# A change to a kernel

A Trainium2 kernel in raw Bass. Each change is traced through the code before it is run; then its result is given, and at the end why.

## The inputs

From the reference program:

~~~python
kernel_name = 'mk_seq_preln_d1_jaxref_r4_b929b8'
~~~

The reference program's inputs, by name, type and shape:

~~~text
L0_attn_x: float32 [4, 2048, 256]
L0_attn_W_in: float32 [1024, 256]
L0_attn_conv_w: float32 [512, 1, 4]
L0_attn_conv_b: float32 [512]
L0_attn_W_x: float32 [33, 512]
L0_attn_W_dt: float32 [512, 1]
L0_attn_b_dt: float32 [512]
L0_attn_A_log: float32 [16]
L0_attn_D: float32 [512]
L0_attn_W_out: float32 [256, 512]
L0_ffn_w1_w: float32 [1024, 256]
L0_ffn_w1_s: float32 [1024]
L0_ffn_w2_w: float32 [1024, 256]
L0_ffn_w2_s: float32 [1024]
L0_ffn_h1_w: float32 [1024, 1024]
L0_ffn_h1_s: float32 [1024]
L0_ffn_h2_w: float32 [1024, 1024]
L0_ffn_h2_s: float32 [1024]
L0_ffn_w3_w: float32 [256, 1024]
L0_ffn_w3_s: float32 [256]
~~~

## The kernel

This version passes the check below. Parts that the changes do not touch are left out, as marked.

~~~python
from contextlib import ExitStack
import concourse.bass as bass
from concourse import mybir
F32 = mybir.dt.float32
F32R = mybir.dt.float32r
I32 = mybir.dt.int32
ALU = mybir.AluOpType
ACT = mybir.ActivationFunctionType
P = 128
EPS = 1e-5
LOW = -40.0
HIGH = 40.0
T = 256
NT = T // P
TB = 512
NTB = TB // P
def program(nc, x, w_in, conv_w, conv_b, w_x, w_dt, b_dt, a_log, d_skip, w_out,
            w1, s1, w2, s2, h1, t1, h2, t2, w3, s3, x1_dram, out):
    BATCH, SEQ, DIM = x.shape
    DI = w_out.shape[0]
    TAPS = conv_w.shape[-1]
    NS = a_log.shape[0]
    HID = w1.shape[1]
    KD, ET, KH = DIM // P, DI // P, HID // P
    CHUNKS = BATCH * SEQ // T
    PER_SEQ = SEQ // T
    CB = BATCH * SEQ // TB
    HALO = TAPS - 1
# ... lines 29 to 31 left out
    ROW_B, ROW_C, ROW_DT = 0, 32, 64
# ... lines 33 to 37 left out
    with ExitStack() as ctx:
        def sb(name, shape, dt=F32, where=ctx):
            return where.enter_context(nc.sbuf_tensor(name, shape, dt))
        def sem(name):
            return ctx.enter_context(nc.semaphore(name))
        ident = sb("ident", [P, P])
# ... lines 44 to 51 left out
        a_only = ctx.enter_context(ExitStack())
        w_in_sb = sb("w_in_sb", [P, KD, 2 * DI], where=a_only)
        w_x_sb = sb("w_x_sb", [P, ET, P], where=a_only)
        w_out_sb = sb("w_out_sb", [P, ET, DIM], where=a_only)
        conv_w_sb = sb("conv_w_sb", [P, ET, TAPS], where=a_only)
        conv_b_sb = sb("conv_b_sb", [P, ET], where=a_only)
        w_dt_sb = sb("w_dt_sb", [P, ET], where=a_only)
        b_dt_sb = sb("b_dt_sb", [P, ET], where=a_only)
        d_sb = sb("d_sb", [P, ET], where=a_only)
        neg_a = sb("neg_a", [P, NS], where=a_only)
        conv_diag = sb("conv_diag", [P, ET, TAPS, P], where=a_only)
        d_diag = sb("d_diag", [P, ET, P], where=a_only)
        keep = sb("keep", [P, CHUNKS + 1], where=a_only)
        keep_next = sb("keep_next", [P, 2], where=a_only)
        x_sb = sb("x_sb", [P, 2, NT, DIM], where=a_only)
        bn = sb("bn", [P, NT, 6], where=a_only)
        mv = sb("mv", [P, NT, 2], where=a_only)
        log_var = sb("log_var", [P, NT], where=a_only)
        rstd = sb("rstd", [P, NT], where=a_only)
        xn = sb("xn", [P, NT, DIM], where=a_only)
        xnT = sb("xnT", [P, KD, T], where=a_only)
        xp = sb("xp", [P, ET, HALO + T], where=a_only)
        sig = sb("sig", [P, ET, T], where=a_only)
# ... lines 75 to 92 stand in the diff
        low_found = sb("low_found", [P, 1], I32, where=a_only)
        not_exact = sb("not_exact", [P, 1], where=a_only)
        ones = sb("ones", [P, 1], where=a_only)
        a_only.close()
        xb = sb("xb", [P, 2, NTB, DIM])
# ... lines 98 to 101 left out
        xn_b = sb("xn_b", [P, NTB, DIM])
        silu_b = sb("silu_b", [P, 2, TB])
        prod_b = sb("prod_b", [P, NTB, DIM])
        out_sb = sb("out_sb", [P, 2, NTB, DIM])
# ... lines 106 to 108 left out
        high = {name: sb(f"{name}_high", shape, F32R) for name, shape in row_shapes.items()}
        low = {name: sb(f"{name}_low", shape, F32R) for name, shape in row_shapes.items()}
# ... lines 111 to 120 stand in the diff
        setup = sem("setup")
        a_ready = sem("a_ready")
# ... lines 123 to 125 left out
        stats_ready = sem("stats_ready")
        logvar_done = sem("logvar_done")
# ... lines 128 to 134 stand in the diff
        zmin_ready = sem("zmin_ready")
        soft_step = sem("soft_step")
        dt_ready = sem("dt_ready")
        u_ready = sem("u_ready")
        decay_ready = sem("decay_ready")
        ub_ready = sem("ub_ready")
        scan_done = sem("scan_done")
        carry_ready = sem("carry_ready")
# ... lines 143 to 153 stand in the diff
        def after(eng, s, value):
# ... lines 155 to 213 stand in the diff
            act.wait_ge(step, base + 2)
            nc.scalar.activation(dst, dst, ACT.Exp, scale=-1.0).then_inc(step, 1)
        RING = 6
# ... lines 217 to 219 left out
        J_OUT = J_H2 + KH
# ... lines 221 to 260 left out
        def on_flag(eng, pass_b):
            eng.wait_ge(flag_ready, 1)
            value = eng.value_load(flag[0:1, 0:1])
# ... lines 264 to 283 left out
        def _(sp):
            sp.dma_start(w_in_sb[:], w_in.rearrange("(k p) n -> p k n", p=P)).then_inc(weights_in, 16)
            sp.dma_start(conv_w_sb[:], conv_w.rearrange("(e p) o k -> p e (o k)", p=P)).then_inc(weights_in, 16)
            for dst, src in ((conv_b_sb, conv_b), (w_dt_sb, w_dt), (b_dt_sb, b_dt), (d_sb, d_skip)):
                sp.dma_start(dst[:], src).then_inc(weights_in, 16)
            sp.dma_start(neg_a[:], a_log.rearrange("(o n) -> o n", o=1).to_broadcast([P, NS])).then_inc(weights_in, 16)
            sp.dma_start(w_out_sb[:], w_out.rearrange("(k p) n -> p k n", p=P)).then_inc(weights_in, 16)
            sp.wait_ge(setup, 6)
            w_x_rows = w_x.rearrange("(k p) n -> p k n", p=P)
            sp.dma_start(w_x_sb[:, :, ROW_B:ROW_B + NS], w_x_rows[:, :, 0:NS]).then_inc(weights_in, 16)
            sp.dma_start(w_x_sb[:, :, ROW_C:ROW_C + NS], w_x_rows[:, :, NS:2 * NS]).then_inc(weights_in, 16)
            with nc.allow_non_contiguous_dma(reason="the one column of dt, once"):
                sp.dma_start(w_x_sb[:, :, ROW_DT:ROW_DT + 1], w_x_rows[:, :, 2 * NS:]).then_inc(weights_in, 16)
            def both(first, first_value, second, second_value):
                values = [v if isinstance(v, int) else sp.snap(v) for v in (first_value, second_value)]
                sp.wait_ge(setup, 6)
                after(sp, first, values[0])
                after(sp, second, values[1])
            def load_x(c, par):
                both(xn_ready, c - 1, x_in, 16 * c)
                sp.dma_start(x_sb[:, par:par + 1], x_rows[:, bass.ds(c, 1)]).then_inc(x_in, 16)
            def load_res(c, par):
                both(x1_ready, c - 1, xres_in, 16 * c)
                sp.dma_start(x_res[:, par:par + 1], x_rows[:, bass.ds(c, 1)]).then_inc(xres_in, 16)
            def store_x1(c, par):
                both(x1_ready, c + 1, x1_out, 16 * c)
                sp.dma_start(x1_rows[:, bass.ds(c, 1)], x1_sb[:, par:par + 1]).then_inc(x1_out, 16)
            load_x(0, 0)
            load_x(1, 1)
            load_res(0, 0)
            load_res(1, 1)
            for dst, src in ((full["w1"], w1), (full["w2"], w2), (full["h1"], h1), (full["h2"], h2), (full["w3"], w3)):
                sp.dma_start(dst[:], src.rearrange("(k p) n -> p k n", p=P)).then_inc(mlp_weights_in, 16)
            for k, s in enumerate((s1, s2, t1, t2)):
                sp.dma_start(scales[:, k], s).then_inc(mlp_weights_in, 16)
            sp.dma_start(s3_row[:], s3.rearrange("(o n) -> o n", o=1).to_broadcast([P, DIM])).then_inc(mlp_weights_in, 16)
            load_x(2, 0)
            load_x(3, 1)
# ... lines 322 to 330 stand in the diff
            for c in (CHUNKS - 2, CHUNKS - 1):
                store_x1(c, c % 2)
            sp.wait_ge(x1_out, 16 * CHUNKS)
            sp.wait_ge(carry_ready, NS * CHUNKS)
# ... lines 335 to 337 left out
            def body(c, par, more):
                if more:
                    load_b(c + 1, 1 - par)
                both(out_ready, c + 1, out_stored, 16 * c)
                sp.dma_start(out_rows[:, bass.ds(c, 1)], out_sb[:, par:par + 1]).then_inc(out_stored, 16)
            def pass_b(exact):
                load_b(0, 0)
                bodies_b(sp, body)
# ... lines 346 to 348 left out
        def _(pool):
            nc.gpsimd.memset(w_x_sb[:], 0.0).then_inc(setup, 1)
            nc.gpsimd.memset(ident[:], 1.0).then_inc(setup, 1)
# ... lines 352 to 354 left out
            nc.gpsimd.memset(xp[:], 0.0).then_inc(setup, 1)
            pool.wait_ge(setup, 6)
            nc.gpsimd.affine_select(out=ident[:], in_=ident[:], compare_op=ALU.is_equal, fill=0.0, base=0,
                                    pattern=[[-1, P]], channel_multiplier=1).then_inc(setup, 1)
# ... lines 359 to 365 stand in the diff
                pool.wait_ge(u_ready, c + 1)
                pool.wait_ge(keep_ready, c + 1)
                def carry_out(n):
                    pool.wait_ge(scan_done, NS * c + n + 1)
                    nc.gpsimd.tensor_tensor(carry[:, n, :], h[:, n % 2, :, T - 1],
# ... lines 371 to 377 stand in the diff
                                            ALU.mult).then_inc(ub_ready, 1)
                    if n >= 1:
# ... lines 380 to 386 stand in the diff
                    nc.gpsimd.tensor_copy(rounded["h2"][:], full["h2"][:]).then_inc(rounded_pool, 1)
            on_flag(pool, pass_b)
        @block.scalar
        def _(act):
            nc.scalar.preload_act_table_set("natural_log_exp_and_others")
            act.wait_ge(weights_in, 16 * 11)
            nc.scalar.activation(neg_a[:], neg_a[:], ACT.Exp).then_inc(a_ready, 1)
            act.wait_ge(diag_ready, 1)
            act.wait_ge(setup, 8)
            def after_setup(s, value):
                value = value if isinstance(value, int) else act.snap(value)
                act.wait_ge(setup, 8)
# ... lines 399 to 451 stand in the diff
                nc.scalar.activation(keep_next[:, par:par + 1], keep[:, bass.ds(c + 1, 1)], ACT.Copy).then_inc(keep_ready, 1)
                for n in range(NS):
# ... lines 454 to 464 stand in the diff
                nc.scalar.activation(log_var_b[:], mv_b[:, :, 1], ACT.Ln, bias=eps[:, 0:1]).then_inc(logvar_b_done, 1)
                act.wait_ge(logvar_b_done, c + 1)
                nc.scalar.activation(rstd_b[:], log_var_b[:], ACT.Exp, scale=-0.5).then_inc(rstd_b_ready, 1)
            def take(job, dst, func, scale, done):
                bank, place, of_bank = job
                act.wait_ge(ring_full, place + 1)
                nc.scalar.activation(dst, ring[bank], func, scale=scale).then_inc(ring_taken[bank], 1)
                act.wait_ge(ring_taken[bank], of_bank + 1)
                act.sem_inc(done, 1)
            def take_wide(job, row, slot, func, scale):
                after(act, rows_split, row - WIDE + 1)
                take(job, wide[:, slot], func, scale, wide_ready)
            def turned_rows(c, par, exact):
                for d in range(KD):
                    if exact:
                        take_wide(turn_job(c, d), split_turn(c, d), wide_turn_slot(par, d), ACT.Copy, 1.0)
                    else:
                        take(turn_job(c, d), whole["xnT_b"][:, d], ACT.Copy, 1.0, xnT_b_ready)
            def high_gated(c, par, o):
                row = split_job(c, o)
                act.wait_ge(wide_ready, row + 1)
                nc.scalar.activation(high["act1"][:, o], wide[:, wide_slot(par, o)], ACT.Copy).then_inc(high_ready, 1)
            def pass_b(exact):
                def body(c, par, more):
                    for o in range(KH):
                        if not exact:
                            after(act, gated_ready, KH * c + o - 1)
                        elif o >= 2:
                            act.wait_ge(wide_ready, split_job(c, o - 2) + 1)
                        take(ring_job(c, J_L1 + 2 * o), silu_b[:, o % 2], ACT.Silu, scales[:, 0, o:o + 1], silu_b_ready)
                        if exact and o >= 1:
                            high_gated(c, par, o - 1)
                    if exact:
                        high_gated(c, par, KH - 1)
                    if more:
                        rstd_of(c + 1)
                    for o in range(KH):
                        if exact:
                            take_wide(ring_job(c, J_H1 + o), split_job(c, S_H1 + o), wide_slot(par, S_H1 + o), ACT.Gelu, scales[:, 2, o:o + 1])
                        else:
                            take(ring_job(c, J_H1 + o), whole["act2"][:, o], ACT.Gelu, scales[:, 2, o:o + 1], hidden1_ready)
                    if more:
                        turned_rows(c + 1, 1 - par, exact)
                    for o in range(KH):
                        if exact:
                            slot = wide_slot(par, S_H2 + o - (0 if more else KD))
                            take_wide(ring_job(c, J_H2 + o), split_job(c, S_H2 + o), slot, ACT.Gelu, scales[:, 3, o:o + 1])
                        else:
                            take(ring_job(c, J_H2 + o), whole["act1"][:, o], ACT.Gelu, scales[:, 3, o:o + 1], hidden2_ready)
                if exact:
                    nc.scalar.activation(rounded["w3"][:], full["w3"][:], ACT.Copy).then_inc(rounded_act, 1)
                rstd_of(0)
                turned_rows(0, 0, exact)
                bodies_b(act, body)
            on_flag(act, pass_b)
        @block.vector
        def _(dve):
# ... lines 522 to 524 left out
            nc.vector.tensor_scalar(neg_a[:], neg_a[:], -1.0, None, ALU.mult)
            for e in range(ET):
                for k in range(TAPS):
# ... lines 528 to 535 stand in the diff
                    last.then_inc(bn_done, 1)
                    dve.wait_ge(setup, 8)
                    dve.wait_ge(bn_done, c + 1)
# ... lines 539 to 587 stand in the diff
                    dve.wait_ge(ub_ready, NS * c + n + 1)
                    for q in range(NT):
# ... lines 590 to 602 stand in the diff
                                                       op0=ALU.mult, op1=ALU.add).then_inc(y_added[q], 1)
                recur(0)
                for n in range(NS):
                    if n + 1 < NS:
# ... lines 607 to 609 left out
                    if isinstance(c, int) and c == 0 and n >= 2:
                        look_at_weights(2 * (n - 2))
                        look_at_weights(2 * (n - 2) + 1)
            pieces = [full[name][:].rearrange("p k n -> p (k n)")[:, at:at + PIECE].bitcast(I32)
                      for name, shape in mlp_shapes.items() for at in range(0, shape[1] * shape[2], PIECE)]
            assert len(pieces) + 2 <= 2 * NS - 2 and len(pieces) + 3 == FLAG_STEPS
            def look_at_weights(step):
# ... lines 617 to 627 left out
                elif step == last_or + 1:
                    nc.vector.tensor_scalar(low_bits, low_bits, LOW_MASK, None, ALU.bitwise_and).then_inc(flag_step, 1)
                elif step == last_or + 2:
# ... lines 631 to 637 stand in the diff
            def stats_b(c, par):
# ... lines 639 to 647 left out
            def normalize_b(c, par):
                dve.wait_ge(rstd_b_ready, c + 1)
                for q in range(NTB):
                    last = nc.vector.tensor_scalar(xn_b[:, q], xb[:, par, q], mv_b[:, q, 0:1], rstd_b[:, q:q + 1],
                                                   ALU.subtract, ALU.mult)
                last.then_inc(xn_b_ready, 1)
            def gate(c, par, o, exact):
                bank, place, of_bank = ring_job(c, J_L1 + 2 * o + 1)
                dve.wait_ge(silu_b_ready, KH * c + o + 1)
                dve.wait_ge(ring_full, place + 1)
                if exact:
                    row = split_job(c, o)
                    after(dve, rows_split, row - WIDE + 1)
                    dst = wide[:, wide_slot(par, o)]
                else:
                    dst = whole["act1"][:, o]
                nc.vector.scalar_tensor_tensor(out=dst, in0=ring[bank], scalar=scales[:, 1, o:o + 1], in1=silu_b[:, o % 2],
                                               op0=ALU.mult, op1=ALU.mult).then_inc(ring_taken[bank], 1)
                dve.wait_ge(ring_taken[bank], of_bank + 1)
                dve.sem_inc(wide_ready if exact else gated_ready, 1)
            def take_high(row, slot, dst):
                dve.wait_ge(wide_ready, row + 1)
                nc.vector.tensor_copy(dst, wide[:, slot]).then_inc(high_ready, 1)
            def take_low(row, slot, high_part, dst):
                dve.wait_ge(high_ready, row + 1)
                nc.vector.tensor_tensor(dst, wide[:, slot], high_part.bitcast(F32), ALU.subtract).then_inc(rows_split, 1)
# ... lines 674 to 681 left out
            def pass_b(exact):
                def body(c, par, more):
                    if more:
                        stats_b(c + 1, 1 - par)
                    for o in range(KH):
                        gate(c, par, o, exact)
                        if exact and o >= 1:
                            low_gated(c, par, o - 1)
                    if exact:
                        low_gated(c, par, KH - 1)
                    if more:
                        normalize_b(c + 1, 1 - par)
                    if exact:
                        for o in range(KH):
                            split("act2", o, split_job(c, S_H1 + o), wide_slot(par, S_H1 + o))
                        if more:
                            split_turned(c + 1, 1 - par)
                        for o in range(KH):
                            split("act1", o, split_job(c, S_H2 + o), wide_slot(par, S_H2 + o - (0 if more else KD)))
                    for j in range(NTB // 2):
                        bank, place, of_bank = ring_job(c, J_OUT + j)
                        dve.wait_ge(ring_full, place + 1)
                        nc.vector.tensor_tensor(prod_b[:, 2 * j:2 * j + 2], ring[bank].rearrange("p (n d) -> p n d", n=2),
                                                s3_row[:].rearrange("p (o d) -> p o d", o=1).to_broadcast([P, 2, DIM]),
                                                ALU.mult).then_inc(ring_taken[bank], 1)
                        dve.wait_ge(ring_taken[bank], of_bank + 1)
                    after(dve, out_stored, 16 * (c - 1))
                    nc.vector.tensor_tensor(out_sb[:, par], prod_b[:], xb[:, par], ALU.add).then_inc(out_ready, 1)
# ... lines 710 to 716 left out
                bodies_b(dve, body)
            on_flag(dve, pass_b)
        @block.tensor
        def _(pe):
            pe.wait_ge(weights_in, 16 * 11)
            pe.wait_ge(setup, 8)
# ... lines 723 to 789 stand in the diff
                    for q in range(NT):
                        after(pe, y_added[q], NS * c + n)
                        for e in range(ET):
                            last = nc.tensor.transpose(turned[q][:, e * P:(e + 1) * P], h[:, n % 2, e, q * P:(q + 1) * P], ident[:])
                        last.then_inc(turn_full[q], 1)
                    between(n)
                    if n % 2 == 0:
                        k = n // 2 + 2
                        if k < PAIRS:
                            pair_rows(c, par, k)
                        elif more:
                            pair_rows(c + 1, 1 - par, k - PAIRS)
# ... lines 802 to 808 stand in the diff
            pe.wait_ge(mlp_weights_in, 16 * 10)
            def free(job):
                bank, place, of_bank = job
                after(pe, ring_taken[bank], of_bank)
                return ring[bank]
            def turn_rows(c):
                pe.wait_ge(xn_b_ready, c + 1)
                for d in range(KD):
                    bank = free(turn_job(c, d))
                    for q in range(NTB):
                        last = nc.tensor.transpose(bank[:, q * P:(q + 1) * P], xn_b[:, q, d * P:(d + 1) * P], ident[:])
                    last.then_inc(ring_full, 1)
            def pass_b(exact):
# ... lines 822 to 830 left out
                def layer(c, job0, weights, rows, first_split, rows_ready):
                    first = RING // 2
# ... lines 833 to 845 left out
                def body(c, par, more):
                    if exact:
                        pe.wait_ge(rows_split, split_turn(c, KD - 1) + 1)
                    else:
                        pe.wait_ge(xnT_b_ready, KD * (c + 1))
                    parts = parts_of("xnT_b")
                    for o in range(KH):
                        for j, weights in enumerate((weights_of("w1"), weights_of("w2"))):
                            bank = free(ring_job(c, J_L1 + 2 * o + j))
                            for d in range(KD):
                                for i, part in enumerate(parts):
                                    last = nc.tensor.matmul(bank, weights[:, d, o * P:(o + 1) * P], part[:, d],
                                                            start=(d + i == 0), stop=(d == KD - 1 and i == len(parts) - 1))
                            last.then_inc(ring_full, 1)
                    layer(c, J_H1, weights_of("h1"), "act1", 0, gated_ready)
                    if more:
                        turn_rows(c + 1)
                    if exact and isinstance(c, int) and c == 0:
                        pe.wait_ge(rounded_pool, 1)
                        pe.wait_ge(rounded_act, 1)
                    layer(c, J_H2, weights_of("h2"), "act2", S_H1, hidden1_ready)
                    banks_of = [free(ring_job(c, J_OUT + j)) for j in range(NTB // 2)]
                    parts = parts_of("act1")
                    w3_of = weights_of("w3")
                    for half in range(2):
                        for k in range(KH):
                            if half == 0:
                                wait_row(c, k, S_H2, hidden2_ready)
                            for j, bank in enumerate(banks_of):
                                q = 2 * j + half
                                for i, part in enumerate(parts):
                                    last = nc.tensor.matmul(bank[:, half * DIM:(half + 1) * DIM], part[:, k, q * P:(q + 1) * P], w3_of[:, k],
                                                            start=(k + i == 0), stop=(k == KH - 1 and i == len(parts) - 1))
                                if half == 1 and k == KH - 1:
                                    last.then_inc(ring_full, 1)
# ... lines 881 to 911 left out
~~~

## The check

Each version is built for the chip and then run in the instruction-level simulator with its race detector on. The run must end, and the outputs must be finite and agree with the reference within bounds. A version can fail by a data race, a semaphore race, a deadlock, NaN or inf, wrong values, a read of memory that it has not written, or a refusal by the build. The simulator fills memory that was never written with NaN and refuses most reads of bytes that still belong to an earlier tile. The race detector takes semaphore waits and drains, with what follows from them, as order. Queue order serves between TensorE's matmuls and transposes, except in the row-tile case below; on another engine it does not order a compute instruction's write after an earlier compute instruction's read, whatever the distance. It also counts as data races, when nothing orders them, two engines on one PSUM bank and 32-partition quadrant, reads included; two matmuls from different row tiles of one tiling mode into one bank and quadrant; and two Pool instructions in which different Q7 cores both read or both write the same 16 partitions, the cores being counted from each operand's start partition. A wait on an engine's compute instruction covers its earlier compute instructions. Most reads of SBUF or PSUM bytes last written under another tensor's name are refused, padding included.

## Change 1, to the kernel above

~~~diff
--- before.py
+++ after.py
@@ -75,18 +75,19 @@
         xc = sb("xc", [P, ET, T], where=a_only)
         ssm = sb("ssm", [P, 2, T], where=a_only)
         c_tok = sb("c_tok", [P, 2, NT, NS], where=a_only)
-        z = sb("z", [P, ET, T], where=a_only)
-        soft = sb("soft", [P, ET, T], where=a_only)
         dt = sb("dt", [P, 2, ET, T], where=a_only)
         u = sb("u", [P, 2, ET, T], where=a_only)
         b_row = sb("b_row", [P, 2, 2, T], where=a_only)
         ub = sb("ub", [P, 2, ET, T], where=a_only)
+        decay = sb("decay", [P, 2, ET, T], where=a_only)
         h = sb("h", [P, 2, ET, T], where=a_only)
         carry = sb("carry", [P, NS, ET], where=a_only)
         acc = sb("acc", [P, 2, NT, DI], where=a_only)
         gsig = sb("gsig", [P, NT, DI], where=a_only)
         g = sb("g", [P, NT, DI], where=a_only)
         gT = gsig[:].rearrange("p n d -> p (n d)").rearrange("p (e t) -> p e t", t=T)
+        z = g[:].rearrange("p n d -> p (n d)").rearrange("p (e t) -> p e t", t=T)
+        soft = sig
         low_bits = gsig[:].rearrange("p n d -> p (n d)").bitcast(I32)
         x_res = sb("x_res", [P, 2, NT, DIM], where=a_only)
         x1_sb = sb("x1_sb", [P, 2, NT, DIM], where=a_only)
@@ -111,10 +112,10 @@
         WIDE = 4
         wide = sb("wide", [P, WIDE, TB])
         banks = ctx.enter_context(nc.psum_tensor("banks", [P, 8, 512], F32))
-        decay = [banks[:, 2 * s:2 * s + 2, :].rearrange("p b t -> p (b t)").rearrange("p (e t) -> p e t", t=T) for s in range(2)]
-        turned = [banks[:, 4 + n, :] for n in range(NT)]
-        front_bank = banks[:, 6, :]
-        post_bank = banks[:, 7, :]
+        turned = [banks[:, n, :] for n in range(NT)]
+        front_banks = [banks[:, 2 + n, :] for n in range(2)]
+        post_banks = [banks[:, 4 + n, :] for n in range(3)]
+        pair_bank = banks[:, 7, :]
         ring = [banks[:, n, :] for n in range(6)]
         weights_in = sem("weights_in")
         mlp_weights_in = sem("mlp_weights_in")
@@ -128,7 +129,7 @@
         rstd_ready = sem("rstd_ready")
         xn_ready = sem("xn_ready")
         front_full = sem("front_full")
-        front_taken = sem("front_taken")
+        front_taken = {eng: sem(f"front_taken_{eng}") for eng in ("act", "dve")}
         halo_ready = sem("halo_ready")
         silu_step = sem("silu_step")
         xc_ready = sem("xc_ready")
@@ -143,11 +144,14 @@
         keep_ready = sem("keep_ready")
         turn_full = [sem(f"turn_full{n}") for n in range(NT)]
         y_added = [sem(f"y_added{n}") for n in range(NT)]
+        pair_full = sem("pair_full")
+        pair_taken = sem("pair_taken")
         gm_ready = sem("gm_ready")
         gate_step = sem("gate_step")
         g_ready = sem("g_ready")
-        post_full = sem("post_full")
-        post_taken = sem("post_taken")
+        g_turned = sem("g_turned")
+        gT_ready = sem("gT_ready")
+        y_out_full = sem("y_out_full")
         xres_in = sem("xres_in")
         x1_ready = sem("x1_ready")
         x1_out = sem("x1_out")
@@ -155,59 +159,49 @@
             if not (isinstance(value, int) and value <= 0):
                 eng.wait_ge(s, value)
         FJ = 10
-        F_XN, F_XP, F_CONV, F_SSM, F_C, F_DT, F_ACC = 0, 1, 3, 5, 6, 7, 8
-        PE_FRONT = {2: 0, 3: 1, 4: 2, 5: 3, 6: 4, 9: 5, 10: 6, 11: 7, 12: 8, 14: 9}
-        PE_POST = {5: 0, 7: 1, 9: 2}
-        PJ = 3
+        F_XN, F_XP, F_CONV, F_SSM, F_DT, F_C, F_ACC = 0, 1, 3, 5, 6, 7, 8
+        TAKER = {k: "dve" if k in (F_CONV, F_CONV + 1, F_DT) else "act" for k in range(FJ)}
+        PE_FRONT = {0: [F_XP], 1: [F_XP + 1], 2: [F_CONV], 3: [F_CONV + 1], 7: [F_SSM], 8: [F_DT], 9: [F_C], 10: [F_ACC], 11: [F_ACC + 1]}
+        PE_LN = 13
         PAIRS = NS // 2
+        def front_bank(k):
+            return front_banks[k % 2]
         def front_job(c, k):
             return FJ * c + k
-        def post_bank_order(post, more):
-            order = []
-            for n in range(NS):
-                if post and n in PE_POST:
-                    order.append(("p", PE_POST[n]))
-                if n % 2 == 0 and (more or n // 2 + 2 < PAIRS):
-                    order.append(("b", n // 2 + 2))
-            return {job: at for at, job in enumerate(order)}
-        LONG, SHORT = PAIRS + PJ, PAIRS
-        def post_bank_base(c):
-            return 2 if isinstance(c, int) and c == 0 else 2 + SHORT + LONG * (c - 1)
-        def post_bank_job(c, job):
-            first, last = (isinstance(c, int) and c == n for n in (0, CHUNKS - 1))
-            return post_bank_base(c) + post_bank_order(not first, not last)[job]
-        def pair_job(c, k):
-            if k >= 2:
-                return post_bank_job(c, ("b", k))
-            if isinstance(c, int) and c == 0:
-                return k
-            return post_bank_job(c - 1, ("b", PAIRS + k))
-        def post_job(c, j):
-            if isinstance(c, int) and c == CHUNKS - 1:
-                return post_bank_base(c) + LONG - 2 + j
-            return post_bank_job(c + 1, ("p", j))
-        def bodies(front, scan, post, start, eng):
-            def body(c, par, has_front, has_post):
+        def wait_taken(eng, c, k):
+            c, k = c + k // FJ, k % FJ
+            taker = TAKER[k]
+            before = sum(TAKER[i] == taker for i in range(k))
+            each = sum(t == taker for t in TAKER.values())
+            after(eng, front_taken[taker], each * c + before + 1 if not (isinstance(c, int) and c < 0) else 0)
+        def bodies(norm, front, scan, post, start, eng):
+            def body(c, par, has_norm, has_front, has_post):
                 def between(n):
                     if has_post:
                         post(c - 1, 1 - par, n)
                     if has_front:
                         front(c + 1, 1 - par, n)
+                    if has_norm:
+                        norm(c + 2, par, n)
                 scan(c, par, between, has_front)
             for n in range(NS):
+                norm(0, 0, n)
+            for n in range(NS):
                 front(0, 0, n)
+            for n in range(NS):
+                norm(1, 1, n)
             start()
-            body(0, 0, True, False)
-            body(1, 1, True, True)
+            body(0, 0, True, True, False)
+            body(1, 1, True, True, True)
             with eng.Fori(1, CHUNKS // 2 - 1) as pair:
-                body(2 * pair, 0, True, True)
-                body(2 * pair + 1, 1, True, True)
-            body(CHUNKS - 2, 0, True, True)
-            body(CHUNKS - 1, 1, False, True)
+                body(2 * pair, 0, True, True, True)
+                body(2 * pair + 1, 1, True, True, True)
+            body(CHUNKS - 2, 0, False, True, True)
+            body(CHUNKS - 1, 1, False, False, True)
             for n in range(NS):
                 post(CHUNKS - 1, 1, n)
         def sigmoid(dst, src, ready, value, step, base, act):
-            act.wait_ge(ready, value)
+            after(act, ready, value)
             nc.scalar.activation(dst, src, ACT.Exp, scale=-1.0).then_inc(step, 1)
             act.wait_ge(step, base + 1)
             nc.scalar.activation(dst, dst, ACT.Ln, bias=1.0).then_inc(step, 1)
@@ -322,9 +316,9 @@
             with sp.Fori(1, CHUNKS // 2 - 1) as pair:
                 for k in range(2):
                     c = 2 * pair + k
+                    load_x(c + 2, k)
                     store_x1(c - 2, k)
                     load_res(c, k)
-                    load_x(c + 2, k)
             for c in (CHUNKS - 2, CHUNKS - 1):
                 store_x1(c - 2, c % 2)
                 load_res(c, c % 2)
@@ -359,7 +353,7 @@
             nc.gpsimd.memset(keep[:, 0:CHUNKS:PER_SEQ], 0.0).then_inc(setup, 1)
             pool.wait_ge(setup, 8)
             def front(c, par, n):
-                if n == NS - 1:
+                if n == 13:
                     pool.wait_ge(dt_ready, c + 1)
                     nc.gpsimd.tensor_tensor(u[:, par], dt[:, par], xc[:], ALU.mult).then_inc(u_ready, 1)
             def scan(c, par, between, more):
@@ -371,7 +365,7 @@
                                             keep_next[:, par:par + 1].to_broadcast([P, ET]), ALU.mult).then_inc(carry_ready, 1)
                 for n in range(NS):
                     if n % 2 == 0:
-                        pool.wait_ge(post_taken, pair_job(c, n // 2) + 1)
+                        pool.wait_ge(pair_taken, PAIRS * c + n // 2 + 1)
                     after(pool, scan_done, NS * c + n - 1)
                     nc.gpsimd.tensor_tensor(ub[:, n % 2], u[:, par],
                                             b_row[:, (n // 2) % 2, n % 2:n % 2 + 1, :].to_broadcast([P, ET, T]),
@@ -380,7 +374,7 @@
                         carry_out(n - 1)
                     between(n)
                 carry_out(NS - 1)
-            bodies(front, scan, lambda c, par, n: None, lambda: None, pool)
+            bodies(lambda c, par, n: None, front, scan, lambda c, par, n: None, lambda: None, pool)
             pool.wait_ge(mlp_weights_in, 16 * 10)
             def pass_b(exact):
                 if exact:
@@ -399,53 +393,55 @@
                 after(act, s, value)
             def take_front(c, k, dst, src):
                 act.wait_ge(front_full, front_job(c, k) + 1)
-                nc.scalar.activation(dst, src, ACT.Copy).then_inc(front_taken, 1)
+                nc.scalar.activation(dst, src, ACT.Copy).then_inc(front_taken["act"], 1)
             def take_acc(c, par, q):
                 after(act, gm_ready, c - 1)
-                take_front(c, F_ACC + q, acc[:, par, q], front_bank)
+                take_front(c, F_ACC + q, acc[:, par, q], front_bank(F_ACC + q))
             def take_pair(c, k):
-                act.wait_ge(post_full, pair_job(c, k) + 1)
+                act.wait_ge(pair_full, PAIRS * c + k + 1)
                 after(act, ub_ready, NS * c + 2 * k - 2)
-                nc.scalar.activation(b_row[:, k % 2], post_bank.rearrange("p (n t) -> p n t", n=2), ACT.Copy).then_inc(post_taken, 1)
-            def front(c, par, n):
-                if n == 2:
+                nc.scalar.activation(b_row[:, k % 2], pair_bank.rearrange("p (n t) -> p n t", n=2), ACT.Copy).then_inc(pair_taken, 1)
+            def norm(c, par, n):
+                if n == 12:
                     act.wait_ge(stats_ready, c + 1)
                     nc.scalar.activation(log_var[:], mv[:, :, 1], ACT.Ln, bias=eps[:, 0:1]).then_inc(logvar_done, 1)
                     act.wait_ge(logvar_done, c + 1)
                     nc.scalar.activation(rstd[:], log_var[:], ACT.Exp, scale=-0.5).then_inc(rstd_ready, 1)
-                if n == 4:
-                    take_front(c, F_XN, xnT[:].rearrange("p k t -> p (k t)"), front_bank)
-                if n == 5:
+            def front(c, par, n):
+                if n == 0:
+                    take_front(c, F_XN, xnT[:].rearrange("p k t -> p (k t)"), front_bank(F_XN))
+                if n == 3:
                     act.wait_ge(front_full, front_job(c, F_XP) + 1)
                     goes_on = keep[:, 0:1] if isinstance(c, int) and c == 0 else keep_next[:, 1 - par:2 - par]
                     after(act, keep_ready, c)
                     nc.scalar.activation(xp[:, :, 0:HALO], xp[:, :, T:T + HALO], ACT.Copy,
                                          scale=goes_on).then_inc(halo_ready, 1)
                     act.wait_ge(halo_ready, c + 1)
-                if n in (5, 7):
-                    j = (n - 5) // 2
-                    take_front(c, F_XP + j, xp[:, 2 * j:2 * j + 2, HALO:], front_bank.rearrange("p (e t) -> p e t", e=2))
-                if n == 9:
-                    sigmoid(sig[:], xc[:], front_taken, front_job(c, F_CONV) + 2, silu_step, 3 * c, act)
+                if n in (3, 4):
+                    j = n - 3
+                    take_front(c, F_XP + j, xp[:, 2 * j:2 * j + 2, HALO:], front_bank(F_XP + j).rearrange("p (e t) -> p e t", e=2))
+                if n == 7:
+                    sigmoid(sig[:], xc[:], front_taken["dve"], 3 * c + 2, silu_step, 3 * c, act)
+                if n == 10:
+                    take_front(c, F_SSM, ssm[:, par], front_bank(F_SSM)[:, 0:T])
                 if n == 11:
-                    take_front(c, F_SSM, ssm[:, par], front_bank[:, 0:T])
-                if n == 12:
-                    take_front(c, F_C, c_tok[:, par], front_bank[:, 0:NT * P].rearrange("p (n r) -> p n r", n=NT)[:, :, ROW_C:ROW_C + NS])
-                if n == 14:
                     act.wait_ge(zmin_ready, c + 1)
                     nc.scalar.activation(soft[:], soft[:], ACT.Exp).then_inc(soft_step, 1)
                     act.wait_ge(soft_step, 2 * c + 1)
                     nc.scalar.activation(soft[:], soft[:], ACT.Ln, bias=1.0).then_inc(soft_step, 1)
+                if n == 13:
+                    take_front(c, F_C, c_tok[:, par], front_bank(F_C)[:, 0:NT * P].rearrange("p (n r) -> p n r", n=NT)[:, :, ROW_C:ROW_C + NS])
+                if n in (14, 15):
+                    take_acc(c, par, n - 14)
                 if n == 15:
-                    take_acc(c, par, 0)
                     take_pair(c, 0)
             def post(c, par, n):
-                if n == 3:
+                if n == 5:
                     sigmoid(gsig[:], g[:], gm_ready, c + 1, gate_step, 3 * c, act)
-                if n in (7, 9):
-                    j = (n - 7) // 2
-                    act.wait_ge(post_full, post_job(c, j) + 1)
-                    nc.scalar.activation(gT[:, 2 * j:2 * j + 2], post_bank.rearrange("p (e t) -> p e t", e=2), ACT.Copy).then_inc(post_taken, 1)
+                if n in (8, 9):
+                    j = n - 8
+                    act.wait_ge(g_turned, 2 * c + j + 1)
+                    nc.scalar.activation(gT[:, 2 * j:2 * j + 2], post_banks[j].rearrange("p (e t) -> p e t", e=2), ACT.Copy).then_inc(gT_ready, 1)
             def scan(c, par, between, more):
                 act.wait_ge(dt_ready, c + 1)
                 after_setup(carry_ready, NS * (c - 1))
@@ -454,11 +450,9 @@
                     if n % 2 == 1:
                         take_pair(c, (n + 1) // 2) if n < NS - 1 else None
                     after(act, scan_done, NS * c + n - 1)
-                    nc.scalar.activation(decay[n % 2], dt[:, par], ACT.Exp, scale=neg_a[:, n:n + 1]).then_inc(decay_ready, 1)
-                    if n == 1:
-                        take_acc(c, par, 1)
+                    nc.scalar.activation(decay[:, n % 2], dt[:, par], ACT.Exp, scale=neg_a[:, n:n + 1]).then_inc(decay_ready, 1)
                     between(n)
-            bodies(front, scan, post, lambda: None, act)
+            bodies(norm, front, scan, post, lambda: None, act)
             act.wait_ge(mlp_weights_in, 16 * 10)
             def rstd_of(c):
                 act.wait_ge(stats_b_ready, c + 1)
@@ -528,8 +522,8 @@
                     nc.vector.tensor_scalar(conv_diag[:, e, k], ident[:], conv_w_sb[:, e, k:k + 1], None, ALU.mult)
                 last = nc.vector.tensor_scalar(d_diag[:, e], ident[:], d_sb[:, e:e + 1], None, ALU.mult)
             last.then_inc(diag_ready, 1)
-            def front(c, par, n):
-                if n == 0:
+            def norm(c, par, n):
+                if n == 6:
                     dve.wait_ge(x_in, 16 * (c + 1))
                     for q in range(NT):
                         last = nc.vector.bn_stats(bn[:, q], x_sb[:, par, q])
@@ -539,49 +533,49 @@
                     for q in range(NT):
                         last = nc.vector.bn_aggr(mv[:, q], bn[:, q])
                     last.then_inc(stats_ready, 1)
-                if n == 1:
+                if n == 11:
                     dve.wait_ge(rstd_ready, c + 1)
                     for q in range(NT):
                         last = nc.vector.tensor_scalar(xn[:, q], x_sb[:, par, q], mv[:, q, 0:1], rstd[:, q:q + 1],
                                                        ALU.subtract, ALU.mult)
                     last.then_inc(xn_ready, 1)
-                if n in (6, 7):
-                    j = n - 6
+            def front(c, par, n):
+                if n in (2, 3):
+                    j = n - 2
                     dve.wait_ge(front_full, front_job(c, F_CONV + j) + 1)
                     for i in range(2):
                         e = 2 * j + i
-                        last = nc.vector.tensor_scalar(xc[:, e], front_bank[:, i * T:(i + 1) * T], conv_b_sb[:, e:e + 1],
+                        last = nc.vector.tensor_scalar(xc[:, e], front_bank(F_CONV + j)[:, i * T:(i + 1) * T], conv_b_sb[:, e:e + 1],
                                                        LOW, ALU.add, ALU.max)
-                    last.then_inc(front_taken, 1)
-                if n == 8:
+                    last.then_inc(front_taken["dve"], 1)
+                if n == 5:
                     dve.wait_ge(silu_step, 3 * c + 3)
                     nc.vector.tensor_tensor(xc[:], xc[:], sig[:], ALU.mult).then_inc(xc_ready, 1)
-                if n == 12:
+                if n == 7:
+                    after(dve, g_turned, 2 * (c - 1))
                     dve.wait_ge(front_full, front_job(c, F_DT) + 1)
                     for e in range(ET):
-                        last = nc.vector.tensor_scalar(z[:, e], front_bank[:, 0:T], w_dt_sb[:, e:e + 1], b_dt_sb[:, e:e + 1], ALU.mult, ALU.add)
-                    last.then_inc(front_taken, 1)
-                    dve.wait_ge(front_taken, front_job(c, F_DT) + 1)
+                        last = nc.vector.tensor_scalar(z[:, e], front_bank(F_DT)[:, 0:T], w_dt_sb[:, e:e + 1], b_dt_sb[:, e:e + 1], ALU.mult, ALU.add)
+                    last.then_inc(front_taken["dve"], 1)
+                    dve.wait_ge(front_taken["dve"], 3 * (c + 1))
                     nc.vector.tensor_scalar(soft[:], z[:], HIGH, None, ALU.min).then_inc(zmin_ready, 1)
-                if n == 13:
+                if n == 9:
                     dve.wait_ge(soft_step, 2 * c + 2)
                     nc.vector.tensor_tensor(dt[:, par], z[:], soft[:], ALU.max).then_inc(dt_ready, 1)
             def post(c, par, n):
-                if n == 1:
+                if n == 0:
                     for q in range(NT):
                         dve.wait_ge(y_added[q], NS * (c + 1))
                     nc.vector.tensor_scalar(g[:], acc[:, par], LOW, None, ALU.max).then_inc(gm_ready, 1)
-                if n == 3:
+                if n == 4:
                     dve.wait_ge(gate_step, 3 * c + 3)
                     nc.vector.tensor_tensor(g[:], g[:], gsig[:], ALU.mult).then_inc(g_ready, 1)
-                if n == 10:
-                    dve.wait_ge(post_full, post_job(c, 2) + 1)
+                if n == 13:
+                    dve.wait_ge(y_out_full, c + 1)
                     dve.wait_ge(xres_in, 16 * (c + 1))
                     after(dve, x1_out, 16 * (c - 1))
-                    nc.vector.tensor_tensor(x1_sb[:, par].rearrange("p n d -> p (n d)"), post_bank,
+                    nc.vector.tensor_tensor(x1_sb[:, par].rearrange("p n d -> p (n d)"), post_banks[2],
                                             x_res[:, par].rearrange("p n d -> p (n d)"), ALU.add).then_inc(x1_ready, 1)
-                    dve.wait_ge(x1_ready, c + 1)
-                    dve.sem_inc(post_taken, 1)
             def scan(c, par, between, more):
                 def recur(n):
                     dve.wait_ge(decay_ready, NS * c + n + 1)
@@ -590,13 +584,13 @@
                         after(dve, turn_full[q], NS * c + n - 1)
                     after(dve, carry_ready, NS * c + n - 1)
                     for e in range(ET):
-                        last = nc.vector.tensor_tensor_scan(h[:, n % 2, e], decay[n % 2][:, e], ub[:, n % 2, e],
+                        last = nc.vector.tensor_tensor_scan(h[:, n % 2, e], decay[:, n % 2, e], ub[:, n % 2, e],
                                                             carry[:, n, e:e + 1], ALU.mult, ALU.add)
                     last.then_inc(scan_done, 1)
                 def add_y(n):
                     for q in range(NT):
                         if n == 0:
-                            dve.wait_ge(front_taken, front_job(c, F_ACC) + q + 1)
+                            wait_taken(dve, c, F_ACC + q)
                         dve.wait_ge(turn_full[q], NS * c + n + 1)
                         after(dve, y_added[q], NS * c + n)
                         nc.vector.scalar_tensor_tensor(out=acc[:, par, q], in0=turned[q], scalar=c_tok[:, par, q, n:n + 1], in1=acc[:, par, q],
@@ -631,7 +625,7 @@
                     nc.vector.tensor_reduce(low_found[:], low_bits, mybir.AxisListType.X, ALU.max).then_inc(flag_step, 1)
                 else:
                     nc.vector.tensor_scalar(not_exact[:], low_found[:], 0.0, None, ALU.not_equal).then_inc(flag_step, 1)
-            bodies(front, scan, post, lambda: None, dve)
+            bodies(norm, front, scan, post, lambda: None, dve)
             dve.wait_ge(count_ready, 1)
             nc.vector.tensor_copy(flag[:], ring[0][0:1, 0:1]).then_inc(flag_ready, 1)
             dve.wait_ge(mlp_weights_in, 16 * 10)
@@ -723,67 +717,76 @@
             pe.wait_ge(diag_ready, 1)
             def select(row):
                 return ident[:, row:row + 1].to_broadcast([P, P])
-            def front(c, par, n):
-                job = PE_FRONT.get(n)
-                if job is None:
-                    return
-                after(pe, front_taken, front_job(c, job))
-                if job == F_XN:
+            def norm(c, par, n):
+                if n == PE_LN:
+                    wait_taken(pe, c, F_XN - 2)
                     pe.wait_ge(xn_ready, c + 1)
                     for q in range(NT):
                         for d in range(KD):
-                            last = nc.tensor.transpose(front_bank[:, d * T + q * P:d * T + (q + 1) * P], xn[:, q, d * P:(d + 1) * P], ident[:])
-                elif job < F_CONV:
+                            last = nc.tensor.transpose(front_bank(F_XN)[:, d * T + q * P:d * T + (q + 1) * P], xn[:, q, d * P:(d + 1) * P], ident[:])
+                    last.then_inc(front_full, 1)
+            def front(c, par, n):
+                for job in PE_FRONT.get(n, []):
+                    front_work(c, par, job)
+            def front_work(c, par, job):
+                bank = front_bank(job)
+                wait_taken(pe, c, job - 2)
+                if job in (F_XP, F_XP + 1):
+                    if job == F_XP:
+                        wait_taken(pe, c, F_XN)
                     for j in range(2):
                         e = 2 * (job - F_XP) + j
                         for d in range(KD):
-                            last = nc.tensor.matmul(front_bank[:, j * T:(j + 1) * T], w_in_sb[:, d, e * P:(e + 1) * P], xnT[:, d],
+                            last = nc.tensor.matmul(bank[:, j * T:(j + 1) * T], w_in_sb[:, d, e * P:(e + 1) * P], xnT[:, d],
                                                     start=(d == 0), stop=(d == KD - 1))
-                elif job < F_SSM:
+                elif job in (F_CONV, F_CONV + 1):
+                    if job == F_CONV:
+                        wait_taken(pe, c, F_XP + 1)
                     for j in range(2):
                         e = 2 * (job - F_CONV) + j
                         for tap in range(TAPS):
-                            last = nc.tensor.matmul(front_bank[:, j * T:(j + 1) * T], conv_diag[:, e, tap], xp[:, e, tap:tap + T],
+                            last = nc.tensor.matmul(bank[:, j * T:(j + 1) * T], conv_diag[:, e, tap], xp[:, e, tap:tap + T],
                                                     start=(tap == 0), stop=(tap == TAPS - 1))
                 elif job == F_SSM:
                     pe.wait_ge(xc_ready, c + 1)
                     for e in range(ET):
-                        last = nc.tensor.matmul(front_bank[:, 0:T], w_x_sb[:, e], xc[:, e], start=(e == 0), stop=(e == ET - 1))
+                        last = nc.tensor.matmul(bank[:, 0:T], w_x_sb[:, e], xc[:, e], start=(e == 0), stop=(e == ET - 1))
+                elif job == F_DT:
+                    wait_taken(pe, c, F_SSM)
+                    last = nc.tensor.matmul(bank[:, 0:T], select(ROW_DT), ssm[:, par], start=True, stop=True)
                 elif job == F_C:
                     for q in range(NT):
-                        last = nc.tensor.transpose(front_bank[:, q * P:(q + 1) * P], ssm[:, par, q * P:(q + 1) * P], ident[:])
-                elif job == F_DT:
-                    last = nc.tensor.matmul(front_bank[:, 0:T], select(ROW_DT), ssm[:, par], start=True, stop=True)
+                        last = nc.tensor.transpose(bank[:, q * P:(q + 1) * P], ssm[:, par, q * P:(q + 1) * P], ident[:])
                 else:
                     q = job - F_ACC
                     for d in range(KD):
-                        nc.tensor.matmul(front_bank, xnT[:, d, q * P:(q + 1) * P], w_in_sb[:, d, DI:2 * DI], start=(d == 0), stop=False)
+                        nc.tensor.matmul(bank, xnT[:, d, q * P:(q + 1) * P], w_in_sb[:, d, DI:2 * DI], start=(d == 0), stop=False)
                     for e in range(ET):
-                        last = nc.tensor.matmul(front_bank[:, e * P:(e + 1) * P], xc[:, e, q * P:(q + 1) * P], d_diag[:, e],
+                        last = nc.tensor.matmul(bank[:, e * P:(e + 1) * P], xc[:, e, q * P:(q + 1) * P], d_diag[:, e],
                                                 start=False, stop=(e == ET - 1))
                 last.then_inc(front_full, 1)
             def post(c, par, n):
-                job = PE_POST.get(n)
-                if job is None:
-                    return
-                pe.wait_ge(post_taken, post_job(c, job))
-                if job < 2:
+                if n == 6:
                     pe.wait_ge(g_ready, c + 1)
-                    for i in range(2):
-                        e = 2 * job + i
-                        for q in range(NT):
-                            last = nc.tensor.transpose(post_bank[:, i * T + q * P:i * T + (q + 1) * P], g[:, q, e * P:(e + 1) * P], ident[:])
-                else:
+                    for j in range(2):
+                        for i in range(2):
+                            e = 2 * j + i
+                            for q in range(NT):
+                                last = nc.tensor.transpose(post_banks[j][:, i * T + q * P:i * T + (q + 1) * P], g[:, q, e * P:(e + 1) * P], ident[:])
+                        last.then_inc(g_turned, 1)
+                if n == 12:
+                    pe.wait_ge(gT_ready, 2 * (c + 1))
+                    after(pe, x1_ready, c)
                     for q in range(NT):
                         for e in range(ET):
-                            last = nc.tensor.matmul(post_bank[:, q * DIM:(q + 1) * DIM], gT[:, e, q * P:(q + 1) * P], w_out_sb[:, e],
+                            last = nc.tensor.matmul(post_banks[2][:, q * DIM:(q + 1) * DIM], gT[:, e, q * P:(q + 1) * P], w_out_sb[:, e],
                                                     start=(e == 0), stop=(e == ET - 1))
-                last.then_inc(post_full, 1)
+                    last.then_inc(y_out_full, 1)
             def pair_rows(c, par, k):
-                after(pe, post_taken, pair_job(c, k))
+                after(pe, pair_taken, PAIRS * c + k)
                 for j in range(2):
-                    last = nc.tensor.matmul(post_bank[:, j * T:(j + 1) * T], select(ROW_B + 2 * k + j), ssm[:, par], start=True, stop=True)
-                last.then_inc(post_full, 1)
+                    last = nc.tensor.matmul(pair_bank[:, j * T:(j + 1) * T], select(ROW_B + 2 * k + j), ssm[:, par], start=True, stop=True)
+                last.then_inc(pair_full, 1)
             def scan(c, par, between, more):
                 for n in range(NS):
                     pe.wait_ge(scan_done, NS * c + n + 1)
@@ -802,7 +805,7 @@
             def start():
                 pair_rows(0, 0, 0)
                 pair_rows(0, 0, 1)
-            bodies(front, scan, post, start, pe)
+            bodies(norm, front, scan, post, start, pe)
             pe.wait_ge(flag_step, FLAG_STEPS)
             last = nc.tensor.matmul(ring[0][0:1, 0:1], not_exact[:], ones[:], start=True, stop=True)
             last.then_inc(count_ready, 1)
~~~

### Trace

**Step 1. Inventory.**
- Buffers: `z` becomes a view of `g`, `soft` becomes `sig`, and `decay` moves from PSUM to SBUF `[P, 2, ET, T]`.
- Banks: `turned` 0-1, `front_banks` 2-3, `post_banks` 4-6, `pair_bank` 7.
- Semaphores: `front_taken` is split by taker. `pair_full`, `pair_taken`, `g_turned`, `gT_ready` and `y_out_full` replace `post_full` and `post_taken`.
- Tables: F_DT=6, F_C=7; `TAKER`, a new `PE_FRONT`, `PE_LN = 13`, `wait_taken`.
- `bodies`: a new stage `norm` runs two chunks ahead. The prologue is norm(0), front(0), norm(1), `start()`.
- SP: `load_x` moves ahead of `store_x1`.
- Pool: `u` at n=13; ub waits on `pair_taken`.
- ACT, DVE, PE: each `front` is split into norm and front, with new places n; the posts are re-placed.

**Step 2. Space and operands.** The views fix DI=512 and ET=4. The removed `z` and `soft` are 4×256×4 = 4096 bytes per partition each, and the new `decay` is 8192, so the sum does not change. The eight banks are disjoint. `tensor_tensor_scan` now reads two SBUF inputs that both start at partition 0. Nothing here is illegal for its engine.

**Step 3. Front ring counts.** PE must raise `front_full` in job order. Body c does jobs 1 to 9 of chunk c+1 at n=0..11, then job 0 of c+2 at n=13, which is in order. The banks alternate by k%2, and FJ=10 is even, so job-2 is the bank's last user. For F_XN, `wait_taken(pe, c, F_XN - 2)` gives chunk c-1, job 8, on bank 0. ACT takes 7 per chunk and DVE takes 3, each in its own order. For F_ACC the ACT value is 7c+5+1, which matches XN, XP, XP+1, SSM, C before it. The counts are right.

**Step 4. Does `z` overwrite `g` while PE still transposes it?** In body 1, front(2) on DVE at n=7 has `after(dve, g_turned, 2 * (c - 1))`, which is 2. Post(0) on PE at n=6 raises it to 2. In the other direction, `g[:]` is written at post n=0 after `z` was read for `dt`. DVE has by then waited on `decay_ready` of that chunk, which ACT raises only after `dt_ready`. That orders both directions.

**Step 5. Does `soft` overwrite `sig` under DVE's own earlier read?** The multiply at n=5 raises `xc_ready`. PE's F_SSM waits for it, F_DT follows on PE, and DVE waits on `front_full` for F_DT before the min. The next ACT write of `sig` waits for `front_taken["dve"]` at 3c+2, which follows the max that read `soft`. Closed by those two waits.

**Step 6. A steady body: do the new places cross?** The order inside DVE's scan loop is partly left out (lines 607 to 609); `recur(n + 1)` stands under `if n + 1 < NS`, and it is taken as issued before `between(n)`.
- DVE at 2 waits for PE's F_CONV, which waits for ACT at 4. ACT's decay 4 needs `scan_done` for recur(2), already issued.
- DVE at 5 waits for ACT at 7, which needs recur(5).
- DVE at 7 waits for PE at 8, which waits for ACT at 10. These need recur(8).
- DVE at 11 waits for ACT at 12.
- PE at 11 waits for ACT at 13, which needs recur(11).
- PE at 14 waits for ACT at 15, which takes pair 0 of the next chunk. PE issued that pair at n=12.

On that order every wait reaches back to something already issued, so a steady body advances.

**Step 7. The prologue, per engine.** Here n loops run without a scan between them. Norm(0): DVE raises `stats_ready` to 1, ACT raises `rstd_ready` to 1, DVE raises `xn_ready` to 1, and PE transposes job 0. Front(0): PE's jobs 1 to 9 run against ACT and DVE in dependency order. XP is taken by ACT at 3 and 4, CONV by DVE, the sigmoid at ACT 7, SSM at ACT 10, DT by DVE, exp and ln at ACT 11, C at 13, ACC at 14 and 15. All are satisfiable.

**Step 8. What does ACT do last in front(0)?** The lines are `if n == 15:` and `take_pair(c, 0)`, with no condition on the chunk. `take_pair(0, 0)` begins with `act.wait_ge(pair_full, PAIRS * c + k + 1)`, so it waits for `pair_full` ≥ 1. The only increment is in PE's `pair_rows`. Its first call is `pair_rows(0, 0, 0)` in `start()`.

In `bodies`, `start()` stands after the loop `norm(1, 1, n)`. Can PE get through norm(1) while ACT is held?
- PE at n=13 has `wait_taken(pe, c, F_XN - 2)`, met by ACT's first acc take at n=14, then `pe.wait_ge(xn_ready, c + 1)`, that is 2.
- `xn_ready` reaches 2 only in DVE's norm(1) at n=11, behind `dve.wait_ge(rstd_ready, c + 1)`, again 2.
- `rstd_ready` reaches 2 only in ACT's norm(1) at n=12.
- ACT's norm(1) stands after front(0) n=15 in ACT's queue, behind the wait on `pair_full`.

The cycle is ACT (`pair_full` 1) → PE (`xn_ready` 2) → DVE (`rstd_ready` 2) → ACT.

**Step 9. Could any line break the cycle?** An ACT wait holds its own queue: the Trainium skill states that ScalarE's queue is strict FIFO, and the wait precedes the later Ln and Exp in that stream. TensorE pulls only weight loads ahead, never matmuls past a wait. No other instruction raises `pair_full` or `rstd_ready`. The old order had `start()` directly after front(0), with no norm of chunk 1 between them. In the steady body the same take is harmless, because PE calls `pair_rows(c + 1, ..., 0)` at n=12, before its norm at n=13, and ACT's norm at n=12 stands before its take at n=15. Only the prologue reverses both.

**Step 10. Remaining places.** `x1_ready` guards bank 6 with `after(pe, x1_ready, c)`. `gT` rewriting `gsig` is ordered by `gate_step` and `g_ready`. On SP, the earlier `load_x(c + 2)` waits for `xn_ready` at c+2, which body c-1 can meet. Pool's `u` at 13 waits for `dt_ready`, raised by DVE at 9.

**Step 11. Weighing.** No unordered access was found ahead of the stop. The cycle in the prologue depends on no timing and comes before the first scan, so the forecast is that ACT, PE and DVE hang on one another before chunk 0's scan begins.

Verdict before the run: it deadlocks (chance of passing: 3 in 100).

### Result

The version deadlocked.

~~~text
DeadlockException: Deadlock detected!
simulate(): machine quiescent with 45 timeline(s) still parked — deadlock:
  core 0 I-372: parked on SemWait { wait: SyncWait { sync_type: semaphore, id: 125, ant_name: Some("keep_ready"), wait_mode: sem_ge_imm, wait_value: Some(1), wait_reg: None }, receive_overhead_ns: 8 }
  core 0 I-3863: parked on SemWait { wait: SyncWait { sync_type: semaphore, id: 109, ant_name: Some("rstd_ready"), wait_mode: sem_ge_imm, wait_value: Some(2), wait_reg: None }, receive_overhead_ns: 7 }
  core 0 I-7485: parked on SemWait { wait: SyncWait { sync_type: semaphore, id: 110, ant_name: Some("xn_ready"), wait_mode: sem_ge_imm, wait_value: Some(2), wait_reg: None }, receive_overhead_ns: 29 }
[cut]
~~~

## Trying a fix

Step 8 found it: the message shows DVE's `rstd_ready` wait at 2 and PE's `xn_ready` wait at 2; ACT's `pair_full` wait is not in the printed part, which is cut. PE must run `start()` straight after front(0), before norm(1); the other engines pass an empty `start`.

~~~diff
--- before.py
+++ after.py
@@ -189,7 +189,7 @@
             for n in range(NS):
                 front(0, 0, n)
+            start()
             for n in range(NS):
                 norm(1, 1, n)
-            start()
             body(0, 0, True, True, False)
             body(1, 1, True, True, True)
~~~

PE raises `pair_full` to 1, ACT's take at n=15 raises `pair_taken` to 1, and PE's second `pair_rows` passes; all three engines then enter norm(1). Semaphore totals and memory stay the same. The risk is a fault in the bodies that the stop hid: the places n depend on left-out lines 607 to 609, and a reuse in pass B may lack order. The printed waits favour a pass. Chance of passing: 86 in 100.

The patched version passed the check.

The run confirms that the move ends the deadlock and that nothing behind it fails the check; the patched version was not run on a chip. The patch cures the fault and keeps the whole change. It puts PE's transposes of chunk 1 behind its second `pair_rows`, which waits for ACT's take. "PE must run `start()` straight after front(0)" is too strong: chunk 0's `take_pair(c, 0)` could move to ACT's empty `start` instead.

## Why change 1 failed

The rule comes from the code: each engine's stream stops at its own `wait_ge`, so an increment that lies behind a later stage cannot serve a wait that holds that stage back. Before the change `start()` followed front(0) directly and no norm of chunk 1 stood between them, which protected ACT's first take.

A chip would be harmed too (not run): the Trainium skill's page on debugging hangs names an unsatisfiable set of semaphore waits as a cause of kernel hangs.

The trace in hindsight. The forecast was right, and step 8 decided it.

Step 10 is false: "the earlier `load_x(c + 2)` waits for `xn_ready` at c+2, which body c-1 can meet". `both(xn_ready, c - 1, ...)` called with c+2 gives c+1, which norm(c), run in body c-2 for c of 2 or more, raises.

Step 2 gives the wrong ground in "The views fix DI=512 and ET=4": the view of `g` as `z` fits for any DI, because NT × DI equals ET × T. The copy of a whole 512-wide bank into `acc[:, par, q]` is one place that needs DI=512. The sizes and the verdict do not change.

Step 6 rested on the left-out lines of DVE's scan loop, and said so. The patched version keeps that loop and all the front and norm places, so its pass settles the doubt for the simulator.

To carry over. When a software pipeline gains a stage, walk the prologue separately for each engine: a wait must not depend on an increment that is reached only after something that the waiting engine does behind that wait, whether directly or through other engines.
